# A change to a kernel

A Trainium2 kernel in raw Bass. Each change is traced through the code before it is run; then its result is given, and at the end why.

## The inputs

From the reference program:

~~~python
kernel_name = 'mk_decoder_preln_d1_seqx_r8_90e990'
~~~

The reference program's inputs, by name, type and shape:

~~~text
x: float32 [1, 1024, 128]
ctx_1024: float32 [1, 6404, 128]
L0_attn_down_w: float32 [128, 64]
L0_attn_down_b: float32 [64]
L0_attn_up_w: float32 [64, 128]
L0_attn_up_b: float32 [128]
L0_attn_norm1_w: float32 [64]
L0_attn_norm2_w: float32 [128]
L0_attn_qkv1_w: float32 [32, 96]
L0_attn_qkv1_b: float32 [96]
L0_attn_proj1_w: float32 [32, 32]
L0_attn_proj1_b: float32 [32]
L0_attn_rpb1: float32 [19, 8]
L0_attn_qkv2_w: float32 [32, 96]
L0_attn_qkv2_b: float32 [96]
L0_attn_proj2_w: float32 [32, 32]
L0_attn_proj2_b: float32 [32]
L0_attn_rpb2: float32 [39, 8]
L0_attn_ffn_w1: float32 [128, 256]
L0_attn_ffn_b1: float32 [256]
L0_attn_ffn_w2: float32 [256, 128]
L0_attn_ffn_b2: float32 [128]
L0_xattn_Wq: float32 [128, 128]
L0_ffn_router_w: float32 [128, 8]
L0_ffn_router_b: float32 [8]
L0_ffn_sw1: float32 [128, 256]
L0_ffn_sb1: float32 [256]
L0_ffn_sw2: float32 [256, 128]
L0_ffn_sb2: float32 [128]
L0_ffn_rw1: float32 [8, 128, 256]
L0_ffn_rb1: float32 [8, 256]
L0_ffn_rw2: float32 [8, 256, 128]
L0_ffn_rb2: float32 [8, 128]
~~~

## The kernel

This version passes the check below. Parts that the changes do not touch are left out, as marked.

~~~python
from contextlib import ExitStack
import concourse.bass as bass
from concourse import mybir
F32 = mybir.dt.float32
F32R = mybir.dt.float32r
BF16 = mybir.dt.bfloat16
ALU = mybir.AluOpType
ACT = mybir.ActivationFunctionType
AX = mybir.AxisListType
P = 128
T = 1024
D = 128
NT = T // P
HALVES = 2
TH = NT // HALVES
CH = T // HALVES
DI = 64
C = DI // 2
HD = 4
# ... lines 20 to 25 left out
BRANCHES = (dict(w=10, groups=2, windows=(52, 51)), dict(w=20, groups=4, windows=(27, 25)))
# ... lines 27 to 34 left out
PARTS = (slice(0, FRONT), slice(FRONT, NT))
BIAS_AT = (BRANCHES[1]["w"] * BRANCHES[1]["nh"] * BRANCHES[1]["w"], 0)
BIAS_SEL = BIAS_AT[0] + BRANCHES[0]["w"] * BRANCHES[0]["nh"] * BRANCHES[0]["w"]
BIAS_COLS = BIAS_SEL + 2 * P
BIAS_LOW, BIAS_MASK, BIAS_ROWS = 32, 64, 65
XCOLS = 640
MARGIN = BRANCHES[1]["shift"]
# ... lines 42 to 60 left out
def decoder_layer(nc, x, ctx, first, consts, proj_up, up_w, qkv_w, bias, late, moe_w1, moe_w2,
                  moe_b2, out):
    with ExitStack() as stack:
        def sb(name, shape, dt=F32):
            return stack.enter_context(nc.sbuf_tensor(name, shape, dt))
        def sem(name):
            return stack.enter_context(nc.semaphore(name))
        ps = stack.enter_context(nc.psum_tensor("ps", [P, 8, 512], F32))
        x_sb = sb("x_sb", [P, NT, D])
        first_sb = sb("first_sb", [P, DI + P + P])
        down_sb, ident = first_sb[:, 0:DI + P], first_sb[:, DI + P:DI + 2 * P]
# ... lines 72 to 91 left out
        ident16 = sb("ident16", [P, P], BF16)
        causal16 = sb("causal16", [P, P], BF16)
# ... lines 94 to 120 left out
        hid = sb("hid", [P, 2, NC, CH])
        x1 = [sb(f"x1_{h}", [P, TH, D]) for h in range(2)]
        st2 = [sb(f"st2_{h}", [P, TH, 6]) for h in range(2)]
# ... lines 124 to 130 stand in the diff
        pr = sb("pr", [P, 2, T])
        prT = sb("prT", [P, 2, T])
        nmx = sb("nmx", [P, NT])
# ... lines 134 to 139 stand in the diff
        gt = [sb(f"gt_{h}", [P, TH, E * E]) for h in range(2)]
        eq = [sb(f"eq_{h}", [P, TH, E * E]) for h in range(2)]
        wts = [sb(f"wts_{h}", [P, TH, EX]) for h in range(2)]
        wT = [sb(f"wT_{h}", [EX, CH]) for h in range(2)]
# ... lines 144 to 151 stand in the diff
        w1_lo = sb("w1_lo", [P, EX, HID], F32R)
        with ExitStack() as early:
            hT, sq = [None] * HALVES, [None] * HALVES
            for h in range(HALVES):
                hT[h] = early.enter_context(nc.sbuf_tensor(f"hT_{h}", [P, CH], F32))
                sq[h] = early.enter_context(nc.sbuf_tensor(f"sq_{h}", [P, TH, D], F32))
        xf_hi, xf_lo = [None] * HALVES, [None] * HALVES
# ... lines 159 to 161 left out
        ld_down = sem("ld_down")
        ld_x = [sem("ld_x_0"), sem("ld_x_1")]
        ld_vec = sem("ld_vec")
        ld_proj = sem("ld_proj")
        ld_ctx = sem("ld_ctx")
# ... lines 167 to 170 left out
        ld_moe = sem("ld_moe")
# ... lines 172 to 179 left out
        xf_high_ready = sem("xf_high_ready")
        xf_low_ready = sem("xf_low_ready")
# ... lines 182 to 187 stand in the diff
        pu_ready = sem("pu_ready")
        out_bias_ready = sem("out_bias_ready")
        stats0 = sem("stats0")
        rstd0_ready = sem("rstd0_ready")
# ... lines 192 to 199 left out
        qkv_ps = [sem("qkv10_ps"), sem("qkv20_ps")]
        qkv_act = [sem("qkv10_act"), sem("qkv20_act")]
        half_ready = sem("half_ready")
# ... lines 203 to 206 left out
        wv_ps = [sem("wv10_ps"), sem("wv20_ps")]
# ... lines 208 to 225 left out
        ffn_ps = sem("ffn_ps")
# ... lines 227 to 235 stand in the diff
        g_ready = sem("g_ready")
        v_ps = sem("v_ps")
        v_ready = sem("v_ready")
        s_ps = sem("s_ps")
        max_ready = sem("max_ready")
        p_ready = sem("p_ready")
        pT_ps = sem("pT_ps")
        pT_act = sem("pT_act")
        pT_dve = sem("pT_dve")
        pv_ps = sem("pv_ps")
        x2_ready = sem("x2_ready")
        stats3 = sem("stats3")
        rstd4_ready = sem("rstd4_ready")
        xf_ready = sem("xf_ready")
        xfT_ps = sem("xfT_ps")
        xfT_ready = sem("xfT_ready")
# ... lines 252 to 271 left out
            return ps[:, 4 * h + 1 - b, 0:(HD + 1) * BRANCHES[b]["w"] * BRANCHES[b]["nh"]]
# ... lines 273 to 278 stand in the diff
            return 4 * h + n
# ... lines 280 to 292 stand in the diff
        def _(sp):
            for n, part in enumerate(PARTS):
                sp.dma_start(x_sb[:, part, :], x[:, part, :]).then_inc(ld_x[n], 16)
            sp.dma_start(consts_sb[:], consts).then_inc(ld_vec, 16)
            sp.dma_start(ctx_sb, ctx).then_inc(ld_ctx, 16)
            sp.dma_start(bias_sb, bias).then_inc(ld_bias, 16)
            sp.dma_start(moe_w1_sb[:], moe_w1).then_inc(ld_w1, 16)
            sp.dma_start(late_sb[:], late).then_inc(ld_late, 16)
            sp.dma_start(moe_w2_sb[:], moe_w2).then_inc(ld_moe, 16)
            sp.dma_start(moe_b2_sb[:], moe_b2).then_inc(ld_moe, 16)
# ... lines 303 to 307 left out
            sp.wait_ge(stored, 16 * NT)
        @block.gpsimd
        def _(pool):
            steps = [0]
            def step(ins):
                steps[0] += 1
                ins.then_inc(pool_step, 1)
            def settle():
                pool.wait_ge(pool_step, steps[0])
# ... lines 317 to 320 left out
            def rstd(dst, src, scale, eps, ready):
                step(pool.tensor_scalar(dst, src, scale, eps, ALU.mult, ALU.add))
                settle()
                pool.tensor_tensor(dst, dst, minus_half[:, 0:dst.shape[1]], ALU.pow).then_inc(ready, 1)
            def rstd0_pow(n):
                pool.wait_ge(stats0, PARTS[n].stop)
# ... lines 327 to 332 stand in the diff
                rstd(rstd1[:, PARTS[n]], ss[:, PARTS[n]], 1.0 / DI, 1e-6, rstd1_ready)
            def w1_low(a):
# ... lines 335 to 337 left out
                pool.tensor_tensor(w1_lo[:, e], moe_w1_sb[:, e], w1_hi[:, e].bitcast(F32),
                                   ALU.subtract).then_inc(w1_low_ready, 1)
# ... lines 340 to 344 left out
            def narrow():
                pool.wait_ge(ld_down, 16)
                pool.tensor_copy(ident16[:], ident).then_inc(casts, 1)
                pool.wait_ge(ld_late, 16)
                pool.tensor_copy(causal16[:], causal_sb).then_inc(casts, 1)
# ... lines 350 to 352 left out
            def xs_add(h):
                hs = slice(h * TH, (h + 1) * TH)
                pool.wait_ge(xp_ready, h + 1)
                if h == 0:
                    settle()
                pool.tensor_tensor(xs[:, hs, :], xs[:, hs, :], xp[h][:], ALU.add).then_inc(xs_ready, 1)
# ... lines 359 to 368 stand in the diff
            rstd1_pow(0)
# ... lines 370 to 377 left out
            rstd3_pow(0)
# ... lines 379 to 386 stand in the diff
            src = ps[0:C, 2 + 2 * b:4 + 2 * b, :].rearrange("p a n -> p (a n)")
            if h == 0:
                return winT[b][0:C, a:a + cut], src[:, 0:cut]
            return winT[b][0:C, XCOLS + z + cut:XCOLS + z + T], src[:, cut:T]
        @block.scalar
        def _(act):
            act.dma_start(first_sb[:], first).then_inc(ld_down, 16)
            act.dma_start(qkvw_sb[:], qkv_w).then_inc(ld_qkvw, 16)
            act.dma_start(proj_up_sb[:], proj_up).then_inc(ld_proj, 16)
            act.dma_start(upb_sb[:], up_w).then_inc(ld_proj, 16)
# ... lines 397 to 402 stand in the diff
            def half_copy():
                act.wait_ge(ld_down, 16)
                act.activation(half_ident[:], ident, ACT.Copy, scale=0.5).then_inc(half_ready, 1)
            def bias_split():
                act.wait_ge(ld_bias, 16)
                act.activation(bias_parts[:], bias_sb, ACT.Copy).then_inc(bias_high, 1)
            def window_cols(b, h):
# ... lines 410 to 412 left out
                dst, src = window_part(b, h)
                act.activation(dst, src, ACT.Copy, scale=cols_sb[0:C, V_N1 + b:V_N1 + b + 1]).then_inc(win_ready[b], 1)
            def qkv_copy(b, h):
                br = BRANCHES[b]
                act.wait_ge(qkv_ps[b], h + 1)
                src = ps[:, qkv_bank(b, h), 0:br["w"] * br["cols"]]
                src = src.rearrange("p (i c h) -> p c i h", i=br["w"], c=3 * HD)
                act.activation(qkv[b][h][:], src, ACT.Copy).then_inc(qkv_act[b], 1)
            def k_copy():
                act.wait_ge(k_ps, 1)
                act.activation(kT[:].rearrange("p (a n) -> p a n", a=2), ps[:, 6:8, :], ACT.Copy).then_inc(k_ready, 1)
            def g_copy():
                act.wait_ge(g_ps, 1)
                act.activation(gT[:].rearrange("p (a n) -> p a n", a=2), ps[:, 6:8, :], ACT.Copy,
                               scale=float(D) ** -0.5).then_inc(g_ready, 1)
# ... lines 428 to 446 left out
            def ot_copy(b, h):
# ... lines 448 to 450 left out
                act.activation(ot[b][:], ps[:, bank(h, 1 - b), 0:ot[b].shape[1]], ACT.Copy).then_inc(ot_ready[b], 1)
            def xc20_copy(h):
# ... lines 453 to 455 left out
                at = MARGIN - br["first"][h]
                for a in range(2):
                    src = ps[:, bank(h, 2 + a), :].rearrange("p (i c s) -> p i c s", i=2, s=br["slots"])
                    src = src[:, :, 0:br["chunks"], 0:n]
                    dst = xcT[:, at:at + n * br["w"]].rearrange("p (s c i) -> p i c s", c=br["chunks"], i=4)
                    act.activation(dst[:, 2 * a:2 * a + 2], src, ACT.Identity,
                                   bias=out_bias[:, 0:1]).then_inc(xc20_ready, 1)
# ... lines 463 to 467 left out
            def hT_copy(h):
                act.wait_ge(hT_ps, h + 1)
                act.activation(hT[h][:], ps[:, bank(h, 3), :], ACT.Copy,
                               scale=cols_sb[:, V_N2:V_N2 + 1]).then_inc(hT_ready, 1)
            def ffn_gelu(h, c):
# ... lines 473 to 487 stand in the diff
                    if engine == "act":
# ... lines 489 to 502 stand in the diff
            def wT_copy(h):
                act.wait_ge(wT_ps, h + 1)
                act.activation(wT[h][:], ps[0:EX, bank(h, 2), :], ACT.Copy).then_inc(wT_ready, 1)
            def moe_gelu(h, e, c):
                k = h * EX + e
# ... lines 508 to 513 stand in the diff
            downc_copy()
# ... lines 515 to 520 stand in the diff
            w1_high()
# ... lines 522 to 539 left out
            ffn_gelu(0, 0)
# ... lines 541 to 547 stand in the diff
            softmax(2)
# ... lines 549 to 551 left out
            pT_copy(3)
# ... lines 553 to 565 stand in the diff
            moe_gelu(0, 2, 0)
# ... lines 567 to 580 left out
            moe_gelu(0, 6, 0)
# ... lines 582 to 589 stand in the diff
            moe_gelu(1, 0, 0)
# ... lines 591 to 609 left out
        def _(dve):
            steps = [0]
            def step(ins):
                steps[0] += 1
                ins.then_inc(dve_step, 1)
            def settle():
                dve.wait_ge(dve_step, steps[0])
# ... lines 617 to 631 left out
            def xi_squares(n):
# ... lines 633 to 637 left out
                dve.tensor_tensor(xi[:, part, :], ps[:, 1 - n, 0:tiles * DI].rearrange("p (t n) -> p t n", t=tiles),
                                  spread(rstd0[:, part], 2, DI), ALU.mult).then_inc(xi_taken, 1)
# ... lines 640 to 645 left out
                dve.tensor_reduce(ss[:, part], xi2[:, part, :], AX.X, ALU.add).then_inc(ss_ready, 1)
            def xi_norm(n):
# ... lines 648 to 650 left out
                dve.tensor_tensor(xi2[:, part, :], xi[:, part, :], spread(rstd1[:, part], 2, DI),
                                  ALU.mult).then_inc(xin_ready, 1)
            def window_cols20():
                dve.wait_ge(win_clear, 4)
                dve.wait_ge(win_ps[1], 1)
                dst, src = window_part(1, 0)
                dve.tensor_scalar(dst, src, cols_sb[0:C, V_N1 + 1:V_N1 + 2], None, ALU.mult).then_inc(win_ready[1], 1)
            def bias_low():
                dve.wait_ge(bias_high, 1)
                low = slice(BIAS_LOW, BIAS_MASK)
# ... lines 661 to 666 stand in the diff
                                           ALU.subtract, ALU.mult))
            SHAPE = "p (j i h) -> p j i h"
# ... lines 669 to 678 stand in the diff
                                            spread(q, 1, w), spread(k, 2, w), ALU.mult)
# ... lines 680 to 687 left out
            def window_scores(b, h):
                w = BRANCHES[b]["w"]
                dve.wait_ge(qk_ps[b], h + 1)
                scores = window_sum(b, h).rearrange("p a (j r) -> p a j r", j=w // (b + 1))
# ... lines 692 to 695 left out
                dve.tensor_tensor(rows4, scores, spread(spread(top, 1, w // (b + 1)), 1, b + 1),
                                  ALU.subtract).then_inc(sc_ready[b], 1)
# ... lines 698 to 726 left out
            def xc_add(h):
# ... lines 728 to 731 left out
                at = MARGIN - br["first"][h]
                for a in range(2):
                    chunks = br["chunks"] - a
                    src = ps[:, bank(h, a), :].rearrange("p (i c s) -> p i c s", i=2, s=br["slots"])
                    dst = xcT[:, at:at + (n + 1) * br["w"]]
                    for i in range(2):
                        j = 2 * a + i
                        d = dst[:, j:j + n * br["w"]].rearrange("p (s k) -> p k s", k=br["w"])[:, 0:4 * chunks - 3:4, :]
                        dve.tensor_tensor(d, src[:, i, 0:chunks, 0:n], d, ALU.add).then_inc(xc_ready, 1)
# ... lines 741 to 745 left out
            def xp_norm(h):
                dve.wait_ge(rstd2_ready, h + 1)
                dve.tensor_tensor(sq[h][:], xp[h][:], spread(rstd2[h][:], 2, D), ALU.mult).then_inc(h_ready, 1)
            def moments(src, h, stats):
                for t in range(TH):
                    step(dve.bn_stats(st2[h][:, t, :], src[:, t, :]))
# ... lines 752 to 763 stand in the diff
                dve.tensor_tensor(x1[h][:], ps[:, bank(h, 2), :].rearrange("p (t d) -> p t d", t=TH),
# ... lines 765 to 800 stand in the diff
                step(dve.tensor_tensor(lg[h][:], logits, spread(rows_sb[:, R_RB:R_RB + E], 1, TH), ALU.add))
                settle()
                step(dve.tensor_reduce(lmx[h][:], lg[h][:], AX.X, ALU.max))
                settle()
                dve.tensor_tensor(lg[h][:], lg[h][:], spread(lmx[h][:], 2, E), ALU.subtract).then_inc(lg_ready, 1)
# ... lines 806 to 897 left out
            window_weighted(1, 1, 3)
# ... lines 899 to 905 stand in the diff
            row_max(2)
# ... lines 907 to 924 stand in the diff
# ... lines 925 to 927 left out
# ... lines 928 to 948 stand in the diff
# ... lines 949 to 960 left out
        def _(pe):
            def mm(dst, lhs, rhs, start=True, stop=True):
                return pe.matmul(dst, lhs, rhs, start=start, stop=stop)
            def idle_columns(n):
                pe.wait_ge(cleared, 1)
                zeros = pu[0][:].rearrange("p i d -> p (i d)")
                for _ in range(n):
                    mm(ps[:, 6, :], zeros[:, 0:P], zeros)
# ... lines 969 to 975 stand in the diff
                last.then_inc(xT_ps, 1)
            def xi_rows(n):
                pe.wait_ge(xT_ready, 2)
                pe.wait_ge(downc_ready, 1)
                for t in range(PARTS[n].start, PARTS[n].stop):
                    at = (t - PARTS[n].start) * DI
                    last = mm(ps[:, 1 - n, at:at + DI], xT_sb[:, t * P:(t + 1) * P], downc[:])
# ... lines 983 to 988 stand in the diff
# ... lines 989 to 996 left out
            def qkv_rows(b, h, start=0, stop=None):
# ... lines 998 to 1009 left out
                for i in range(start, stop):
                    for g in range(br["groups"]):
                        last = mm(ps[g * s:(g + 1) * s, qkv_bank(b, h), i * n:(i + 1) * n], cols[:, i, :],
                                  qkvw_sb[:, b, g * n:(g + 1) * n])
                if stop == br["w"]:
# ... lines 1015 to 1021 stand in the diff
                pe.wait_ge(ld_proj, 32)
                pe.wait_ge(ld_vec, 16)
                pe.wait_ge(qkv_act[1], 1)
                for b in range(2):
                    mm(ps[:, 0, 128 * b:128 + 128 * b], projT_sb[:, b, :], up_sb[:, b, :])
                mm(ps[:, 0, 256:257], upb_sb[:], cols_sb[0:DI, V_PB:V_PB + 1]).then_inc(setup_ps, 1)
            def qk_sum(b, h, n):
                banks = window_sum(b, h)
                if n == 0:
# ... lines 1031 to 1039 stand in the diff
                    last = mm(banks[:, a, :], half_ident[:], src[:, 400 * a:400 * a + 400],
# ... lines 1041 to 1043 left out
                if n == 0:
                    pe.wait_ge(bias_ready, 1)
                    k = BIAS_ROWS if h == 0 else BIAS_MASK
                    for a in range(b + 1):
                        at = BIAS_AT[b] + 400 * a
                        mm(banks[:, a, :], bias_parts[0:k, BIAS_SEL + b * P:BIAS_SEL + (b + 1) * P],
                           bias_parts[0:k, at:at + 400], start=False, stop=False)
            def value_sum(b, h, part=0, parts=1):
# ... lines 1052 to 1060 left out
                src = prod[b][:].rearrange("p d (j r) -> p d j r", j=BRANCHES[b]["w"])
                dst = window_out(b, h).rearrange("p (d r) -> p d r", d=HD + 1)
# ... lines 1063 to 1093 left out
            def to_tokens(h):
                pe.wait_ge(xc_ready, 4 * (h + 1))
                pe.wait_ge(xc20_ready, 2 * (h + 1))
                for t in range(TH):
                    at = MARGIN + (h * TH + t) * P
# ... lines 1099 to 1105 left out
            def ffn_hidden(h, c):
                pe.wait_ge(hT_ready, h + 1)
                mm(ps[:, bank(h, c), :], ffn_w1_sb[:, c * P:(c + 1) * P], hT[h][:]).then_inc(ffn_h_ps, 1)
            def ffn_output(h):
                pe.wait_ge(xp_ready, h + 1)
                pe.wait_ge(ffn_h_ready, NC * (h + 1))
                for t in range(TH):
                    for c in range(NC):
# ... lines 1114 to 1144 stand in the diff
                    pe.wait_ge(pT_act, before.count("act"))
                if before.count("dve"):
                    pe.wait_ge(pT_dve, before.count("dve"))
            def p_columns(t, n):
                pe.wait_ge(p_ready, t + 1)
                if t % TH == 0:
                    pe.wait_ge(x1_ready, t // TH + 1)
# ... lines 1152 to 1181 stand in the diff
            def expert_bias(h):
                pe.wait_ge(wT_ready, h + 1)
                pe.wait_ge(ld_moe, 32)
                for t in range(TH):
                    last = mm(ps[:, bank(h, 3), t * D:(t + 1) * D], wT[h][:, t * P:(t + 1) * P], moe_b2_sb[:])
                last.then_inc(b2_ps, 1)
# ... lines 1188 to 1194 stand in the diff
                else:
                    pe.wait_ge(moe_h_ready, NC * (k - 1) + c + 1)
# ... lines 1197 to 1208 stand in the diff
                    pe.wait_ge(moe_taken, TH * (k - 1))
                for t in range(TH):
                    for c in range(NC):
                        last = mm(ps[:, 2 + k % 2, t * D:(t + 1) * D], hid[:, k % 2, c, t * P:(t + 1) * P],
# ... lines 1213 to 1215 left out
            x_columns(0)
# ... lines 1217 to 1222 stand in the diff
            scores_side(0)
# ... lines 1224 to 1258 left out
            ffn_output(0)
# ... lines 1260 to 1266 stand in the diff
            out_project(0, 1)
            scores(2)
# ... lines 1269 to 1278 left out
            h_columns(1)
# ... lines 1280 to 1294 stand in the diff
            output(0, 0)
# ... lines 1296 to 1315 stand in the diff
            hidden(0, 5, 0)
# ... lines 1317 to 1322 left out
            output(0, 5)
# ... lines 1324 to 1330 stand in the diff
            output(0, 7)
# ... lines 1332 to 1361 left out
def kernel(**inputs):
# ... lines 1363 to 1374 left out
    bias = np.zeros((BIAS_ROWS, BIAS_COLS), f)
    for b, (n, br) in enumerate(zip((1, 2), BRANCHES)):
        w, g, nh = br["w"], br["groups"], br["nh"]
        at, sel = BIAS_AT[b], BIAS_SEL + b * P
# ... lines 1379 to 1397 left out
    fold = np.concatenate([slot[:, None] % br["slots"] == np.arange(br["slots"]) for br in BRANCHES], 1).astype(f)
    tri = np.tile(np.tril(np.ones((E, E), f), -1).reshape(1, -1), (P, 1))
    causal = np.triu(np.full((P, P), MASKED, f), 1)
# ... lines 1401 to 1407 stand in the diff
                             attn("up_w").reshape(2, C, D).transpose(1, 0, 2)], 1),
        "up_w": attn("up_w"),
        "qkv_w": np.stack([grouped(n, br["groups"]) for n, br in zip((1, 2), BRANCHES)], 1),
# ... lines 1411 to 1424 left out
~~~

## The check

Each version is built for the chip and then run in the instruction-level simulator with its race detector on. The run must end, and the outputs must be finite and agree with the reference within bounds. A version can fail by a data race, a semaphore race, a deadlock, NaN or inf, wrong values, a read of memory that it has not written, or a refusal by the build. The simulator fills memory that was never written with NaN and refuses most reads of bytes that still belong to an earlier tile.

## Change 1, to the kernel above

~~~diff
--- before.py
+++ after.py
@@ -124,7 +124,7 @@
         mv2 = [sb(f"mv2_{h}", [P, TH, 2]) for h in range(2)]
         rstd3 = [sb(f"rstd3_{h}", [P, TH]) for h in range(2)]
         xl = [sb(f"xl_{h}", [P, TH, D]) for h in range(2)]
-        xlT = [sb(f"xlT_{h}", [P, CH]) for h in range(2)]
+        x1T = [sb(f"x1T_{h}", [P, CH]) for h in range(2)]
         kT = sb("kT", [P, T])
         gT = sb("gT", [P, T])
         v_sb = sb("v_sb", [P, NT, D])
@@ -134,6 +134,8 @@
         den = sb("den", [P, NT])
         rden = sb("rden", [P, NT])
         xfT = [sb(f"xfT_{h}", [P, CH]) for h in range(2)]
+        mv3 = sb("mv3", [P, NT, 2])
+        rstd4 = sb("rstd4", [P, NT])
         lg = [sb(f"lg_{h}", [P, TH, E]) for h in range(2)]
         lmx = [sb(f"lmx_{h}", [P, TH]) for h in range(2)]
         lsum = [sb(f"lsum_{h}", [P, TH]) for h in range(2)]
@@ -144,8 +146,9 @@
         acc = sb("acc", [P, NT, D])
         x2 = [acc[:, h * TH:(h + 1) * TH, :] for h in range(2)]
         xT_sb = acc[:].rearrange("p t d -> p (t d)")
-        ctx_sb = pr[:].rearrange("p a n -> p (a n)")[:, 0:T + 2 * D]
-        ctxT_sb, wqT_sb, wq_sb = ctx_sb[:, 0:T], ctx_sb[:, T:T + D], ctx_sb[:, T + D:T + 2 * D]
+        pr_cols = pr[:].rearrange("p a n -> p (a n)")
+        ctx_sb = pr_cols[:, 0:T + D]
+        ctxT_sb, wqT_sb, wqc = ctx_sb[:, 0:T], ctx_sb[:, T:T + D], pr_cols[:, T + D:T + 2 * D]
         winT = [hid[0:C + 1].rearrange("p a c n -> p (a c n)")[:, 0:HALVES * XCOLS],
                 prT[0:C + 1].rearrange("p a n -> p (a n)")[:, 0:HALVES * XCOLS]]
         w1_hi = sb("w1_hi", [P, EX, HID], F32R)
@@ -182,6 +185,8 @@
         bias_high = sem("bias_high")
         bias_ready = sem("bias_ready")
         xT_ps = sem("xT_ps")
+        wqc_ps = sem("wqc_ps")
+        wqc_ready = sem("wqc_ready")
         xT_ready = sem("xT_ready")
         setup_ps = sem("setup_ps")
         downc_ready = sem("downc_ready")
@@ -227,9 +232,8 @@
         x1_ready = sem("x1_ready")
         stats2 = sem("stats2")
         rstd3_ready = sem("rstd3_ready")
-        xl_ready = sem("xl_ready")
-        xlT_ps = sem("xlT_ps")
-        xlT_ready = sem("xlT_ready")
+        x1T_ps = sem("x1T_ps")
+        x1T_ready = sem("x1T_ready")
         k_ps = sem("k_ps")
         k_ready = sem("k_ready")
         g_ps = sem("g_ps")
@@ -273,6 +277,7 @@
         def qk_parts(h):
             return HD if h == 0 else 2
         W1_CUTS = 3
+        XF_PARTS = ((0, 3), (3, 4))
         def halved(b, h):
             return b == 1 or h == 1
         def bank(h, n):
@@ -280,13 +285,31 @@
         def pT_parts(t):
             if t < 4:
                 return [("act" if t % 2 else "dve", 0, t + 1)]
+            if t < 6:
+                return [("dve", 0, 3), ("act", 3, t + 1)]
             return [("dve", 0, 4), ("act", 4, t + 1)]
+        def pT_bank(t, n):
+            return 2 if t < 4 else 7 if t < 6 or (t, n) == (6, 1) else 4 if t == 6 else 5 + n
+        def value_cols(t):
+            return ps[:, 3, 0:D] if t < 4 else ps[:, 7, 3 * P:4 * P]
+        def xf_place(t):
+            return (3, t + 1) if t < 3 else (2, 0) if t == 3 else (4, t - 4)
         def pT_count(t, engine):
             return sum(e == engine for u in range(t + 1) for e, _, _ in pT_parts(u))
-        def score_banks(t):
+        def score_at(t, a):
             if t < TH:
-                return ps[:, t % 2, :]
-            return ps[:, 4:6, :].rearrange("p a n -> p (a n)")
+                return (t % 2) * 512
+            if t % 2 == 0:
+                return (4 + a) * 512
+            return 6 * 512 if a == 0 else 6 * 512 - P * (t - 3)
+        def score_cols(t):
+            n = P * (t + 1)
+            at = min(score_at(t, a) for a in range(t // 4 + 1))
+            return ps[:].rearrange("p b n -> p (b n)")[:, at:at + n]
+        def key_at(t, k):
+            if t < TH or t % 2 == 0:
+                return k * P
+            return (k - 4) * P if k >= 4 else (k + t - 3) * P
         def parts_before(t):
             return sum(len(pT_parts(u)) for u in range(t))
         @block.sync
@@ -327,6 +350,8 @@
                 rstd(rstd0[:, PARTS[n]], mv[:, PARTS[n], 1], 1.0, 1e-5, rstd0_ready)
             def xs_begin():
                 pool.wait_ge(ld_vec, 16)
+                for n in range(2):
+                    pool.wait_ge(ld_x[n], 16)
                 step(pool.tensor_tensor(xs[:], x_sb[:], spread(rows_sb[:, R_B2:R_B2 + D], 1, NT), ALU.add))
             def rstd1_pow(n):
                 pool.wait_ge(ss_ready, n + 1)
@@ -359,10 +384,9 @@
             def rstd3_pow(h):
                 pool.wait_ge(stats2, TH * (h + 1))
                 rstd(rstd3[h][:], mv2[h][:, :, 1], 1.0, 1e-5, rstd3_ready)
-            def rstd4_pow(h):
-                pool.wait_ge(xl_ready, TH * (h + 1))
-                pool.wait_ge(stats3, TH * (h + 1))
-                rstd(rstd3[h][:], mv2[h][:, :, 1], 1.0, 1e-5, rstd4_ready)
+            def rstd4_pow(t):
+                pool.wait_ge(stats3, t + 1)
+                rstd(rstd4[:, t:t + 1], mv3[:, t, 1:2], 1.0, 1e-5, rstd4_ready)
             rstd0_pow(0)
             rstd0_pow(1)
             xs_begin()
@@ -379,8 +403,14 @@
             rstd2_pow(1)
             xs_add(1)
             rstd4_pow(0)
+            rstd4_pow(1)
+            rstd4_pow(2)
+            rstd4_pow(3)
             rstd3_pow(1)
-            rstd4_pow(1)
+            rstd4_pow(4)
+            rstd4_pow(5)
+            rstd4_pow(6)
+            rstd4_pow(7)
         def window_part(b, h):
             a, z = BRANCHES[b]["first"]
             cut = BRANCHES[b]["windows"][0] * BRANCHES[b]["w"] - a
@@ -397,6 +427,9 @@
             def downc_copy():
                 act.wait_ge(setup_ps, 1)
                 act.activation(downc[:], ps[:, 7, 0:DI], ACT.Copy).then_inc(downc_ready, 1)
+            def wqc_copy():
+                act.wait_ge(wqc_ps, 1)
+                act.activation(wqc, ps[:, 7, DI:DI + P], ACT.Copy).then_inc(wqc_ready, 1)
             def xT_copy(a):
                 act.wait_ge(xT_ps, a + 1)
                 act.activation(xT_sb[:, a * 512:(a + 1) * 512], ps[:, 2 + a, :], ACT.Copy).then_inc(xT_ready, 1)
@@ -473,15 +506,17 @@
                 act.wait_ge(ffn_h_ps, h * NC + c + 1)
                 act.activation(ffn_hid[h][:, c, :], ps[:, bank(h, c), :], ACT.Gelu,
                                bias=cols_sb[:, V_B1 + c:V_B1 + c + 1]).then_inc(ffn_h_ready, 1)
-            def xlT_copy(h):
-                act.wait_ge(xlT_ps, h + 1)
-                act.activation(xlT[h][:], ps[:, bank(h, 3), :], ACT.Copy).then_inc(xlT_ready, 1)
+            def x1T_copy(h):
+                act.wait_ge(x1T_ps, h + 1)
+                act.activation(x1T[h][:], ps[:, bank(h, 3), :], ACT.Copy).then_inc(x1T_ready, 1)
             def softmax(t):
+                h = t // TH
                 act.wait_ge(max_ready, t + 1)
                 if t >= 2:
                     act.wait_ge(pT_ps, parts_before(t - 1))
                 n = P * (t + 1)
-                act.activation(pr[:, t % 2, 0:n], score_banks(t)[:, 0:n], ACT.Exp, bias=nmx[:, t:t + 1],
+                act.activation(pr[:, t % 2, 0:n], score_cols(t), ACT.Exp, bias=nmx[:, t:t + 1],
+                               scale=rstd3[h][:, t % TH:t % TH + 1],
                                accum_out=den[:, t:t + 1]).then_inc(p_ready, 1)
             def pT_copy(t):
                 for n, (engine, a, z) in enumerate(pT_parts(t)):
@@ -489,14 +524,23 @@
                         act.wait_ge(pT_ps, parts_before(t) + n + 1)
                         if t >= 2:
                             act.wait_ge(pv_ps, t - 1)
-                        act.activation(prT[:, t % 2, a * P:z * P], ps[:, bank(t // TH, 2), 0:(z - a) * P],
+                        else:
+                            act.wait_ge(qkv_ps[1], HALVES)
+                        act.activation(prT[:, t % 2, a * P:z * P], ps[:, pT_bank(t, n), 0:(z - a) * P],
                                        ACT.Copy).then_inc(pT_act, 1)
             def xfT_copy(h):
-                act.wait_ge(xfT_ps, h + 1)
-                act.activation(xfT[h][:], ps[:, bank(h, 2), :], ACT.Copy).then_inc(xfT_ready, 1)
-            def xf_high(h):
-                act.wait_ge(xfT_ready, h + 1)
-                act.activation(xf_hi[h][:], xfT[h][:], ACT.Copy).then_inc(xf_high_ready, 1)
+                for n, (a, z) in enumerate(XF_PARTS):
+                    act.wait_ge(xfT_ps, h * TH + z)
+                    at, k = xf_place(h * TH + a)
+                    act.activation(xfT[h][:, a * P:z * P], ps[:, at, k * P:(k + z - a) * P],
+                                   ACT.Copy).then_inc(xfT_ready, 1)
+            def xf_high(h, n):
+                a, z = XF_PARTS[n]
+                act.wait_ge(xfT_ps, h * TH + z)
+                act.wait_ge(ffn_ps, h + 1)
+                at, k = xf_place(h * TH + a)
+                act.activation(xf_hi[h][:, a * P:z * P], ps[:, at, k * P:(k + z - a) * P],
+                               ACT.Copy).then_inc(xf_high_ready, 1)
             def router_exp(h):
                 act.wait_ge(lg_ready, h + 1)
                 act.activation(lg[h][:], lg[h][:], ACT.Exp).then_inc(lexp_ready, 1)
@@ -508,6 +552,8 @@
                 act.wait_ge(moe_h_ps, k * NC + c + 1)
                 if k >= 2:
                     act.wait_ge(moe_ps, k - 1)
+                else:
+                    act.wait_ge(qkv_ps[0], HALVES)
                 i = V_EB1 + e * NC + c
                 act.activation(hid[:, k % 2, c, :], ps[:, c, :], ACT.Gelu,
                                bias=cols_sb[:, i:i + 1]).then_inc(moe_h_ready, 1)
@@ -515,6 +561,7 @@
             xT_copy(0)
             xT_copy(1)
             half_copy()
+            wqc_copy()
             k_copy()
             bias_split()
             g_copy()
@@ -541,7 +588,7 @@
             ffn_gelu(0, 1)
             ot_copy(0, 1)
             ot_copy(1, 1)
-            xlT_copy(0)
+            x1T_copy(0)
             xc20_copy(1)
             softmax(0)
             softmax(1)
@@ -553,13 +600,14 @@
             hT_copy(1)
             ffn_gelu(1, 0)
             ffn_gelu(1, 1)
+            xf_high(0, 0)
+            xf_high(0, 1)
             xfT_copy(0)
-            xf_high(0)
             moe_gelu(0, 0, 0)
             moe_gelu(0, 0, 1)
             router_exp(0)
             moe_gelu(0, 1, 0)
-            xlT_copy(1)
+            x1T_copy(1)
             moe_gelu(0, 1, 1)
             wT_copy(0)
             softmax(4)
@@ -582,8 +630,9 @@
             moe_gelu(0, 6, 1)
             moe_gelu(0, 7, 0)
             moe_gelu(0, 7, 1)
+            xf_high(1, 0)
+            xf_high(1, 1)
             xfT_copy(1)
-            xf_high(1)
             moe_gelu(0, 8, 0)
             moe_gelu(0, 8, 1)
             router_exp(1)
@@ -661,6 +710,7 @@
                 dve.tensor_tensor(bias_parts[low, 0:BIAS_SEL], bias_sb[low, 0:BIAS_SEL],
                                   bias_parts[low, 0:BIAS_SEL].bitcast(F32), ALU.subtract).then_inc(bias_ready, 1)
             def xn_tiles():
+                dve.wait_ge(rstd0_ready, 2)
                 dve.wait_ge(stats0, NT)
                 for t in range(NT):
                     step(dve.tensor_scalar(xn[:, t, :], x_sb[:, t, :], mv[:, t, 0:1], rstd0[:, t:t + 1],
@@ -669,10 +719,9 @@
             def window_product(b, h, d):
                 br = BRANCHES[b]
                 w, nh = br["w"], br["nh"]
-                if d == 0:
-                    dve.wait_ge(qkv_act[b], h + 1)
-                    if h:
-                        dve.wait_ge(wv_ps[b], h)
+                dve.wait_ge(qkv_act[b], h + 1)
+                if h:
+                    dve.wait_ge(wv_ps[b], h)
                 q = qkv[b][h][:, d]
                 k = qkv[b][h][:, HD + d]
                 product = dve.tensor_tensor(prod[b][:, d, :].rearrange(SHAPE, i=w, h=nh),
@@ -752,12 +801,6 @@
                 settle()
                 for t in range(TH):
                     dve.bn_aggr(mv2[h][:, t, :], st2[h][:, t, :]).then_inc(stats, 1)
-            def layernorm(src, h, stats, rstd_ready, ready):
-                dve.wait_ge(stats, TH * (h + 1))
-                dve.wait_ge(rstd_ready, h + 1)
-                for t in range(TH):
-                    dve.tensor_scalar(xl[h][:, t, :], src[:, t, :], mv2[h][:, t, 0:1], rstd3[h][:, t:t + 1],
-                                      ALU.subtract, ALU.mult).then_inc(ready, 1)
             def x1_moments(h):
                 dve.wait_ge(ffn_ps, h + 1)
                 dve.wait_ge(xs_ready, h + 1)
@@ -765,36 +808,50 @@
                                   xs[:, h * TH:(h + 1) * TH, :], ALU.add).then_inc(x1_ready, 1)
                 dve.wait_ge(x1_ready, h + 1)
                 moments(x1[h], h, stats2)
-            def x1_norm(h):
-                layernorm(x1[h], h, stats2, rstd3_ready, xl_ready)
             def row_max(t):
+                h = t // TH
                 dve.wait_ge(s_ps, t + 1)
-                dve.tensor_reduce(nmx[:, t:t + 1], score_banks(t)[:, 0:P * (t + 1)], AX.X, ALU.max,
-                                  negate=True).then_inc(max_ready, 1)
+                step(dve.tensor_reduce(nmx[:, t:t + 1], score_cols(t), AX.X, ALU.max, negate=True))
+                settle()
+                dve.wait_ge(rstd3_ready, h + 1)
+                dve.tensor_tensor(nmx[:, t:t + 1], nmx[:, t:t + 1], rstd3[h][:, t % TH:t % TH + 1],
+                                  ALU.mult).then_inc(max_ready, 1)
             def pT_copy(t):
                 for n, (engine, a, z) in enumerate(pT_parts(t)):
                     if engine == "dve":
                         dve.wait_ge(pT_ps, parts_before(t) + n + 1)
                         if t >= 2:
                             dve.wait_ge(pv_ps, t - 1)
+                        else:
+                            dve.wait_ge(qkv_ps[1], HALVES)
                         dve.tensor_copy(prT[:, t % 2, a * P:z * P],
-                                        ps[:, bank(t // TH, 2), 0:(z - a) * P]).then_inc(pT_dve, 1)
+                                        ps[:, pT_bank(t, n), 0:(z - a) * P]).then_inc(pT_dve, 1)
             def x2_tile(t):
                 h = t // TH
                 dve.wait_ge(p_ready, t + 1)
                 step(dve.reciprocal(rden[:, t:t + 1], den[:, t:t + 1]))
                 settle()
                 dve.wait_ge(pv_ps, t + 1)
-                dve.scalar_tensor_tensor(x2[h][:, t % TH, :], ps[:, bank(h, 3), 0:D], rden[:, t:t + 1],
+                dve.scalar_tensor_tensor(x2[h][:, t % TH, :], value_cols(t), rden[:, t:t + 1],
                                          x1[h][:, t % TH, :], ALU.mult, ALU.add).then_inc(x2_ready, 1)
-            def x2_moments(h):
-                dve.wait_ge(x2_ready, TH * (h + 1))
-                moments(x2[h], h, stats3)
-            def x2_norm(h):
-                layernorm(x2[h], h, stats3, rstd4_ready, xf_ready)
-            def xf_low(h):
-                dve.wait_ge(xf_high_ready, h + 1)
-                dve.tensor_tensor(xf_lo[h][:], xfT[h][:], xf_hi[h][:].bitcast(F32), ALU.subtract).then_inc(xf_low_ready, 1)
+            def x2_moments(t):
+                h = t // TH
+                dve.wait_ge(x2_ready, t + 1)
+                step(dve.bn_stats(st2[h][:, t % TH, :], x2[h][:, t % TH, :]))
+                settle()
+                dve.bn_aggr(mv3[:, t, :], st2[h][:, t % TH, :]).then_inc(stats3, 1)
+            def x2_norm(t):
+                h = t // TH
+                dve.wait_ge(stats3, t + 1)
+                dve.wait_ge(rstd4_ready, t + 1)
+                dve.tensor_scalar(xl[h][:, t % TH, :], x2[h][:, t % TH, :], mv3[:, t, 0:1], rstd4[:, t:t + 1],
+                                  ALU.subtract, ALU.mult).then_inc(xf_ready, 1)
+            def xf_low(h, n):
+                a, z = XF_PARTS[n]
+                dve.wait_ge(xf_high_ready, 2 * h + n + 1)
+                at, k = xf_place(h * TH + a)
+                dve.tensor_tensor(xf_lo[h][:, a * P:z * P], ps[:, at, k * P:(k + z - a) * P],
+                                  xf_hi[h][:, a * P:z * P].bitcast(F32), ALU.subtract).then_inc(xf_low_ready, 1)
             def router_logits(h):
                 dve.wait_ge(lg_ps, h + 1)
                 logits = ps[:, bank(h, 3), 0:TH * E].rearrange("p (t e) -> p t e", t=TH)
@@ -899,7 +956,6 @@
             value_add(1, 1)
             x1_moments(0)
             window_values(1, 1)
-            x1_norm(0)
             row_max(0)
             row_max(1)
             xc_add(1)
@@ -907,18 +963,24 @@
             pT_copy(0)
             row_max(3)
             x2_tile(0)
+            x2_moments(0)
             xp_add(1)
             pT_copy(2)
             x2_tile(1)
+            x2_moments(1)
             x2_tile(2)
+            x2_moments(2)
             xp_norm(1)
             x2_tile(3)
-            x2_moments(0)
+            x2_moments(3)
             x2_norm(0)
-            xf_low(0)
+            x2_norm(1)
+            x2_norm(2)
+            x2_norm(3)
+            xf_low(0, 0)
+            xf_low(0, 1)
             x1_moments(1)
             router_logits(0)
-            x1_norm(1)
             router(0)
             row_max(4)
             acc_begin(0)
@@ -928,21 +990,28 @@
             row_max(5)
             moe_add(0, 2)
             x2_tile(4)
+            x2_moments(4)
             pT_copy(5)
             row_max(6)
             moe_add(0, 3)
             x2_tile(5)
+            x2_moments(5)
             pT_copy(6)
             row_max(7)
             moe_add(0, 4)
             x2_tile(6)
+            x2_moments(6)
             pT_copy(7)
             x2_tile(7)
-            x2_moments(1)
+            x2_moments(7)
             moe_add(0, 5)
-            x2_norm(1)
             moe_add(0, 6)
-            xf_low(1)
+            x2_norm(4)
+            x2_norm(5)
+            x2_norm(6)
+            x2_norm(7)
+            xf_low(1, 0)
+            xf_low(1, 1)
             router_logits(1)
             moe_add(0, 7)
             router(1)
@@ -969,7 +1038,12 @@
             def centre():
                 pe.wait_ge(ld_down, 16)
                 mm(ps[:, 7, 0:DI], down_sb[:, DI:DI + P], down_sb[:, 0:DI]).then_inc(setup_ps, 1)
+            def query_centre():
+                pe.wait_ge(ld_down, 16)
+                pe.wait_ge(ld_ctx, 16)
+                mm(ps[:, 7, DI:DI + P], wqT_sb, down_sb[:, DI:DI + P]).then_inc(wqc_ps, 1)
             def x_columns(a):
+                pe.wait_ge(ld_down, 16)
                 pe.wait_ge(ld_x[a], 16)
                 for t in range(4 * a, 4 * a + 4):
                     last = pe.transpose(ps[:, 2 + a, (t % 4) * P:(t % 4 + 1) * P], x_sb[:, t, :], ident)
@@ -983,6 +1057,8 @@
                 last.then_inc(xi_ps, 1)
             def keys(a):
                 pe.wait_ge(ld_ctx, 16)
+                pe.wait_ge(downc_ready, 1)
+                pe.wait_ge(wqc_ready, 1)
                 last = mm(ps[:, 6 + a, :], wqT_sb, ctxT_sb[:, a * 512:(a + 1) * 512])
                 if a == 1:
                     last.then_inc(k_ps, 1)
@@ -1015,7 +1091,7 @@
                     last.then_inc(qkv_ps[b], 1)
             def scores_side(a):
                 pe.wait_ge(k_ready, 1)
-                last = mm(ps[:, 6 + a, :], wq_sb, kT[:, a * 512:(a + 1) * 512])
+                last = mm(ps[:, 6 + a, :], wqc, kT[:, a * 512:(a + 1) * 512])
                 if a == 1:
                     last.then_inc(g_ps, 1)
             def proj_up():
@@ -1031,9 +1107,9 @@
                     pe.wait_ge(qkv_act[b], h + 1)
                     if b == 1 and h == 0:
                         pe.wait_ge(win_ready[0], 2)
-                        pe.wait_ge(half_ready, 1)
                     if b == 1 and h == 1:
                         pe.wait_ge(v_ready, 1)
+                pe.wait_ge(half_ready, 1)
                 pe.wait_ge(qk_ready[b], n + 1 if h == 0 else HD + 1)
                 src = prod[b][:, n, :]
                 for a in range(b + 1):
@@ -1114,31 +1190,30 @@
                         last = mm(ps[:, bank(h, 2), t * D:(t + 1) * D], ffn_hid[h][:, c, t * P:(t + 1) * P],
                                   ffn_w2_sb[:, c, :], start=(c == 0), stop=(c == NC - 1))
                 last.then_inc(ffn_ps, 1)
-            def xl_columns(h):
-                pe.wait_ge(xl_ready, TH * (h + 1))
+            def x1_columns(h):
+                pe.wait_ge(x1_ready, h + 1)
                 for t in range(TH):
-                    last = pe.transpose(ps[:, bank(h, 3), t * P:(t + 1) * P], xl[h][:, t, :], ident)
-                last.then_inc(xlT_ps, 1)
-            def scores(t):
+                    last = pe.transpose(ps[:, bank(h, 3), t * P:(t + 1) * P], x1[h][:, t, :], ident)
+                last.then_inc(x1T_ps, 1)
+            def scores(t, a=0):
                 h = t // TH
                 if t % TH == 0:
-                    pe.wait_ge(xlT_ready, h + 1)
+                    pe.wait_ge(x1T_ready, h + 1)
                     pe.wait_ge(ffn_h_ready, NC * (h + 1))
                 if t == 0:
                     pe.wait_ge(g_ready, 1)
                     pe.wait_ge(casts, 2)
-                back = 2 if h == 0 else 1
-                if t % TH >= back:
-                    pe.wait_ge(p_ready, t - back + 1)
-                q = xlT[h][:, (t % TH) * P:(t % TH + 1) * P]
-                for a in range(t // 4 + 1):
-                    n = min(512, P * (t + 1) - a * 512)
-                    dst = score_banks(t)[:, a * 512:a * 512 + n]
-                    diagonal = a == t // 4
-                    last = mm(dst, q, gT[:, a * 512:a * 512 + n], stop=not diagonal)
-                    if diagonal:
-                        last = mm(dst[:, n - P:n], ident16[:], causal16[:], start=False)
-                last.then_inc(s_ps, 1)
+                if t % TH >= 2:
+                    pe.wait_ge(p_ready, t - 1 + a)
+                q = x1T[h][:, (t % TH) * P:(t % TH + 1) * P]
+                n = min(512, P * (t + 1) - a * 512)
+                at = score_at(t, a) % 512
+                dst = ps[:, score_at(t, a) // 512, at:at + n]
+                diagonal = a == t // 4
+                last = mm(dst, q, gT[:, a * 512:a * 512 + n], stop=not diagonal)
+                if diagonal:
+                    last = mm(dst[:, n - P:n], ident16[:], causal16[:], start=False)
+                    last.then_inc(s_ps, 1)
             def columns_copied(t, n):
                 before = [e for u in range(t) for e, _, _ in pT_parts(u)] + [e for e, _, _ in pT_parts(t)[:n]]
                 if before.count("act"):
@@ -1152,30 +1227,34 @@
                 columns_copied(t, n)
                 _, a, z = pT_parts(t)[n]
                 for k in range(a, z):
-                    last = pe.transpose(ps[:, bank(t // TH, 2), (k - a) * P:(k - a + 1) * P],
-                                        pr[:, t % 2, k * P:(k + 1) * P], ident)
+                    last = pe.transpose(ps[:, pT_bank(t, n), (k - a) * P:(k - a + 1) * P],
+                                        pr[:, t % 2, key_at(t, k):key_at(t, k) + P], ident)
                 last.then_inc(pT_ps, 1)
             def values(t):
                 columns_copied(t, len(pT_parts(t)))
+                if t == 0:
+                    pe.wait_ge(v_ready, 1)
                 if t % TH:
                     pe.wait_ge(x2_ready, t)
                 for k in range(t + 1):
-                    last = mm(ps[:, bank(t // TH, 3), 0:D], prT[:, t % 2, k * P:(k + 1) * P], v_sb[:, k, :],
+                    last = mm(value_cols(t), prT[:, t % 2, k * P:(k + 1) * P], v_sb[:, k, :],
                               start=(k == 0), stop=(k == t))
                 last.then_inc(pv_ps, 1)
-            def xf_columns(h):
-                pe.wait_ge(xf_ready, TH * (h + 1))
-                for t in range(TH):
-                    last = pe.transpose(ps[:, bank(h, 2), t * P:(t + 1) * P], xl[h][:, t, :], ident)
-                last.then_inc(xfT_ps, 1)
+            def xf_columns(t):
+                pe.wait_ge(xf_ready, t + 1)
+                if t == 4:
+                    columns_copied(7, 0)
+                at, n = xf_place(t)
+                pe.transpose(ps[:, at, n * P:(n + 1) * P], xl[t // TH][:, t % TH, :], ident).then_inc(xfT_ps, 1)
             def router_logits(h):
-                pe.wait_ge(xfT_ready, h + 1)
+                pe.wait_ge(xfT_ready, 2 * (h + 1))
                 pe.wait_ge(ld_late, 16)
                 for t in range(TH):
                     last = mm(ps[:, bank(h, 3), t * E:(t + 1) * E], xfT[h][:, t * P:(t + 1) * P], router_sb)
                 last.then_inc(lg_ps, 1)
             def weight_rows(h):
                 pe.wait_ge(wts_ready, h + 1)
+                pe.wait_ge(xf_low_ready, 2 * (h + 1))
                 for t in range(TH):
                     last = pe.transpose(ps[0:EX, bank(h, 2), t * P:(t + 1) * P], wts[h][:, t, :], ident)
                 last.then_inc(wT_ps, 1)
@@ -1188,7 +1267,7 @@
             def hidden(h, e, c):
                 k = h * EX + e
                 if e == 0:
-                    pe.wait_ge(xf_low_ready, h + 1)
+                    pe.wait_ge(xf_high_ready, 2 * (h + 1))
                 if k == 0:
                     pe.wait_ge(w1_low_ready, W1_CUTS)
                     pe.wait_ge(p_ready, TH)
@@ -1197,12 +1276,15 @@
                 cols = slice(c * P, (c + 1) * P)
                 mm(ps[:, c, :], w1_hi[:, e, cols], xf_hi[h][:], stop=False)
                 mm(ps[:, c, :], w1_lo[:, e, cols], xf_hi[h][:], start=False, stop=False)
+                if e == 0:
+                    pe.wait_ge(xf_low_ready, 2 * (h + 1))
                 mm(ps[:, c, :], w1_hi[:, e, cols], xf_lo[h][:], start=False).then_inc(moe_h_ps, 1)
             def output(h, e):
                 k = h * EX + e
                 pe.wait_ge(moe_h_ready, NC * (k + 1))
                 if k == 0:
                     pe.wait_ge(wT_ready, 1)
+                    pe.wait_ge(ld_moe, 32)
                 elif k == 1:
                     pe.wait_ge(acc_start, 1)
                 else:
@@ -1217,6 +1299,7 @@
             x_columns(1)
             xi_rows(0)
             xi_rows(1)
+            query_centre()
             keys(0)
             keys(1)
             channels(1, 0)
@@ -1260,7 +1343,7 @@
             value_sum(1, 1, 0, 2)
             value_sum(1, 1, 1, 2)
             out_columns(1, 1)
-            xl_columns(0)
+            x1_columns(0)
             out_project(1, 1)
             scores(0)
             scores(1)
@@ -1280,15 +1363,21 @@
             ffn_hidden(1, 0)
             ffn_hidden(1, 1)
             xf_columns(0)
+            xf_columns(1)
+            xf_columns(2)
+            xf_columns(3)
             ffn_output(1)
             router_logits(0)
             hidden(0, 0, 0)
             hidden(0, 0, 1)
             hidden(0, 1, 0)
             hidden(0, 1, 1)
-            xl_columns(1)
+            x1_columns(1)
             hidden(0, 2, 0)
-            scores(4)
+            scores(4, 0)
+            scores(4, 1)
+            scores(5, 0)
+            scores(5, 1)
             weight_rows(0)
             hidden(0, 2, 1)
             expert_bias(0)
@@ -1296,20 +1385,21 @@
             p_columns(4, 0)
             output(0, 1)
             p_columns(4, 1)
-            scores(5)
             output(0, 2)
             values(4)
             hidden(0, 3, 0)
             hidden(0, 3, 1)
             p_columns(5, 0)
-            scores(6)
+            scores(6, 0)
+            scores(6, 1)
             p_columns(5, 1)
             output(0, 3)
             values(5)
             hidden(0, 4, 0)
             p_columns(6, 0)
             hidden(0, 4, 1)
-            scores(7)
+            scores(7, 0)
+            scores(7, 1)
             p_columns(6, 1)
             output(0, 4)
             values(6)
@@ -1324,7 +1414,10 @@
             output(0, 6)
             hidden(0, 7, 0)
             hidden(0, 7, 1)
-            xf_columns(1)
+            xf_columns(4)
+            xf_columns(5)
+            xf_columns(6)
+            xf_columns(7)
             hidden(0, 8, 0)
             hidden(0, 8, 1)
             router_logits(1)
@@ -1401,7 +1494,7 @@
     w2 = np.concatenate([moe("rw2"), moe("sw2")[None]], 0)
     arrays = {
         "x": a["x"][0].reshape(NT, P, D).transpose(1, 0, 2),
-        "ctx": np.concatenate([a["ctx_1024"][0, :T].T, a["L0_xattn_Wq"].T, a["L0_xattn_Wq"]], 1),
+        "ctx": np.concatenate([a["ctx_1024"][0, :T].T, a["L0_xattn_Wq"].T], 1),
         "first": np.concatenate([attn("down_w"), (np.eye(P) - 1.0 / P).astype(f), np.eye(P, dtype=f)], 1),
         "consts": np.concatenate([np.tile(rows, (P, 1)), cols], 1),
         "proj_up": np.stack([np.stack([np.tile(attn(f"proj{n}_w").T, (1, 4)) for n in (1, 2)], 1),
~~~

### Trace

1. Hunks in order.
 - `xlT` becomes `x1T`; `mv3` [P,8,2] and `rstd4` [P,8] are added.
 - `ctx_sb` shrinks to T+D columns; `wqc` takes columns 1152:1280 of `pr`.
 - Semaphores `wqc_ps`, `wqc_ready`, `x1T_ps`, `x1T_ready` are added; the `xl`/`xlT` ones go.
 - `pT_bank`, `value_cols`, `xf_place`, `score_at`, `score_cols` set new PSUM places in banks 2 to 7; `XF_PARTS` splits the tiles and `key_at` gives columns of `pr`.
 - Pool: `xs_begin` waits on `ld_x`; `rstd4_pow` goes per tile.
 - Scalar: `wqc_copy`, `x1T_copy`, a scaled `softmax`, split `xf_high`/`xfT_copy`, extra `qkv_ps` waits.
 - Vector: no `layernorm`; `row_max` multiplies by `rstd3`; per-tile `x2_moments` and `x2_norm`; `xf_low` reads PSUM.
 - Tensor: `query_centre`, `x1_columns`, split `scores`, per-tile `xf_columns`, moved waits, new issue order. Host: `ctx` loses `Wq`.

2. Algebra. The old score was layernorm(x1) times `gT`. Now `mm(ps[:, 7, DI:DI + P], wqT_sb, down_sb[:, DI:DI + P])` gives Wq·C, with C = I − 1/P symmetric. `mm(..., wqc, kT...)` then gives C·Wqᵀ·kT, so x1 times `gT` is the centred score. The rstd enters through `scale=rstd3[h]...` and through `nmx` = −max·rstd; rstd is positive, so the maximum stays the maximum. The masked entries are scaled too; the value of `MASKED` is not printed.

3. Who writes `wqc`? The DMA fills `pr` columns 0:1152, and the host array is 1024+128 wide, which agrees. `wqc_copy` fills 1152:1280. `keys` waits `wqc_ready` before `scores_side` reads it on the same queue. `softmax(1)` overwrites columns 1024:1280, but `scores(0)` waits `g_ready`, so both readers are done.

4. Bank 7 early. `centre` writes 0:64 and `downc_copy` reads it. `query_centre` does not wait for `downc_ready` itself, but `xi_rows`, before it, does. `keys(1)` overwrites the bank after `wqc_ready`. Scalar order is `half_copy`, `wqc_copy`, `k_copy`: no cycle.

5. `x1_columns(0)` writes bank 3 after `x1_ready` 1, one step earlier than before. That increment follows `ffn_ps` 1, so PE had passed `hT_ready` 1 and the `hT_copy(0)` read of bank 3 is over. `xc20_copy(0)` is finished too, by the wait in `to_tokens(0)`. `scores(0)` waits `x1T_ready` before `values(0)` can reuse 0:128.

6. `row_max(t)`: the reduce is a step, `settle()` waits for it, then `rstd3_ready` h+1, then the in-place multiply increments `max_ready`. Same-engine read after write is therefore covered. Scalar's read of `rstd3` follows `max_ready`. `rstd3` is no longer overwritten, since `rstd4` has its own buffer.

7. Score places for the second half.
 - t=4: banks 4 and 5, flat 2048:2688.
 - t=5: a=0 at 3072, a=1 at 2816; columns 2816:3584, keys 4,5 first. `key_at(5,4)`=0 and `key_at(5,0)`=256 agree.
 - t=6: 2048:2944, natural order.
 - t=7: a=1 at 2560, a=0 at 3072; `key_at(7,0)`=512 agrees.
 
 No matmul output crosses a bank. Only the a=1 call increments `s_ps`; matmuls complete in program order by the Trainium skill's TensorE page, so a=0 is done as well.

8. Does t overwrite t−2 or t−1 too early? `scores(6,0)` waits `p_ready` 5, and bank 4 belonged to t=4. `scores(6,1)` waits 6, and its 2560:2944 overlaps t=4 and t=5, both read. `scores(7,0)` waits 6 for bank 6; `scores(7,1)` waits 7 for bank 5. For t=5 there is no wait: bank 6 was freed by `x1_ready` 2, which `x1_columns(1)` took, and 2816:3072 is disjoint from t=4's 2560:2688.

9. That last place shares bank 5: PE may write columns 256:512 while Vector's `row_max(4)` reads 0:128. The PSUM page calls two engines on one bank and quadrant a collision on the chip, whatever the columns. The same pattern returns in bank 7, where `p_columns(5, 0)` writes 0:384 while `x2_tile(4)` may read 384:512, and in bank 3 for `router_logits(0)` against `xf_low(0, 0)`. By bytes they are disjoint. Whether the check's detector counts whole banks is not stated, so this stays an open risk.

10. Transposes of p. t=4: parts 3 and 2 blocks in bank 7, 0:384. t=5: 3 and 3. t=6: part 0 has 4 blocks in bank 4 after `p_ready` 7; part 1 has 3 in bank 7. t=7: banks 5 and 6 after `p_ready` 8. Each part waits `columns_copied`. `value_cols` at 384:512 never meets a transpose. `xf_columns(4)` writes bank 4 after `columns_copied(7, 0)`, which covers the copy of (6,0).

11. xf, first half: tiles 0..2 at bank 3 columns 128:512, tile 3 at bank 2 columns 0:128. `xf_place(0)`=(3,1) with three blocks, `xf_place(3)`=(2,0). `xf_columns(0)` waits `xf_ready` 1, which follows `x2_tile(3)` on Vector. `values(3)` had taken `columns_copied`, so bank 2 is free. Counts: `xfT_ps` 3, 4 then 7, 8; `xf_high_ready` 1..4; `xfT_ready` 2, 4. All are met.

12. Who may overwrite those PSUM reads? `router_logits(0)` writes bank 3 at the bottom, TH*E columns, after `xfT_ready` 2. `weight_rows(0)` writes bank 2 after `xf_low_ready` 2, and `expert_bias(0)` writes bank 3 after that on PE. The second half has bank 4, untouched later in the lines shown.

13. `xf_hi`/`xf_lo` probably lie over `hT`/`sq` (the lines are left out). `ffn_ps` h+1 orders `xf_high` after the `hT[h]` reads. `xf_low` has one PSUM input and one SBUF input, which is legal.

14. `hidden` starts on `xf_high_ready` and takes `xf_low_ready` before its third matmul. Its accumulation in banks 0 and 1 is not cut by another start, since PE issues in order.

15. Deadlock, first half. Vector's `x2_norm(0)` needs `rstd4_ready` 1; Pool gets there after `xs_add(1)`, fed by `xp_add(1)` earlier on Vector. `rstd3_pow(1)` follows `rstd4_pow(3)`, needing `stats3` 4, done by `x2_moments(3)` before `x1_moments(1)`. `row_max(4)` then finds `rstd3_ready` 2.

16. Deadlock, second half. `scores(5)` moved earlier and adds no wait. `p_columns(5, 1)` needs Vector's `pT_copy(5)`, behind `moe_add(0, 2)` and `x2_tile(4)`, whose `output(0, 2)` and `values(4)` precede it on PE. `x2_norm(4)` sits behind `moe_add(0, 6)`; `output(0, 6)` precedes `xf_columns(4)`. Scalar's `xf_high(1, 0)` follows `moe_gelu(0, 7, 1)`, whose `hidden` also comes before. No cycle.

17. `x2_moments(t)` reuses `st2[h]`; the earlier aggregation is finished by `rstd3_ready`. `rstd(rstd4[:, t:t + 1], mv3[:, t, 1:2], ...)` has [P,1] shapes throughout. The added `qkv_ps` waits ask for HALVES = 2, one increment per half. Growth is 96 bytes per partition.

18. Weighing. No byte is found read before its write or overwritten early, and no wait lacks its increment. The riskiest access is `scores(5, 1)` into bank 5 beside t=4's scores: bytes are kept apart by `6 * 512 - P * (t - 3)`, the bank is not. The forecast is a pass, with a bank conflict as the chief alternative.

Verdict before the run: it passes the check (chance of passing: 70 in 100).

### Result

The version failed with a data race.

~~~text
PsumBankConflict: PSUM bank conflict (core 0): DVE READ(ps) and the earlier Activation READ(ps) both use PSUM bank 3, partitions 0-31, and nothing orders them: the earlier instruction is Activation instruction #66 and engine DVE is only synchronized with Activation instructions through #64.
Prior Instruction I-299 : ACT Activation wait:S[xfT_ps]>=3 out=[dt.float32@xfT_0_set:[[512, 128], [1, 384]]] in=[dt.float32@ps_set+1664:[[4096, 128], [1, 384]], 0, 1, 0] func=ActivationFunctionType.Copy  update:S[xfT_ready]++1
Current Instruction I-749 : DVE TensorTensor wait:S[xf_high_ready]>=1 out=[dt.float32r@xf_lo_0_set:[[512, 128], [1, 384]]] in=[dt.float32@ps_set+1664:[[4096, 128], [1, 384]], dt.float32@xf_hi_0_set:[[512, 128], [1, 384]]] op=AluOpType.subtract  update:S[xf_low_ready]++1
~~~

## Trying a fix

The message pairs two reads of bank 3, partitions 0-31: Activation's part 0 of `xfT_copy(0)` (instruction #66) and Vector's `xf_low(0, 0)`. The latter waits only for `xf_high_ready` 1; Vector knows Activation through #64, but the copy follows both `xf_high` calls. The new PSUM operand in `xf_low` set this off: `xf_low` formerly read `xfT`. It must also wait for its part's `xfT_ready`. Byte-disjoint bank sharing needs order too: `router_logits(0)` against `xf_low(0, 0)`; tile 7's transpose against `xf_high(1, 0)`; `scores(5, 1)` against tile 4's readers; bank 7 transposes against `x2_tile`. Waiting early for `p_ready` 5 would deadlock, because `softmax(4)` follows `wT_copy(0)`, which needs `weight_rows(0)`. Therefore `scores(5, 1)` moves behind `p_columns(4, 1)`, and tile 7 moves to bank 5.

~~~diff
--- before.py
+++ after.py
@@ -294,5 +294,5 @@
             return ps[:, 3, 0:D] if t < 4 else ps[:, 7, 3 * P:4 * P]
         def xf_place(t):
-            return (3, t + 1) if t < 3 else (2, 0) if t == 3 else (4, t - 4)
+            return (3, t + 1) if t < 3 else (2, 0) if t == 3 else (4, t - 4) if t < 7 else (5, 0)
         def pT_count(t, engine):
             return sum(e == engine for u in range(t + 1) for e, _, _ in pT_parts(u))
@@ -850,4 +850,5 @@
                 a, z = XF_PARTS[n]
                 dve.wait_ge(xf_high_ready, 2 * h + n + 1)
+                dve.wait_ge(xfT_ready, 2 * h + n + 1)
                 at, k = xf_place(h * TH + a)
                 dve.tensor_tensor(xf_lo[h][:, a * P:z * P], ps[:, at, k * P:(k + z - a) * P],
@@ -1204,5 +1205,5 @@
                     pe.wait_ge(g_ready, 1)
                     pe.wait_ge(casts, 2)
-                if t % TH >= 2:
+                if t % TH + a >= 2:
                     pe.wait_ge(p_ready, t - 1 + a)
                 q = x1T[h][:, (t % TH) * P:(t % TH + 1) * P]
@@ -1226,4 +1227,6 @@
                     pe.wait_ge(x1_ready, t // TH + 1)
                 columns_copied(t, n)
+                if pT_bank(t, n) == 7:
+                    pe.wait_ge(x2_ready, t)
                 _, a, z = pT_parts(t)[n]
                 for k in range(a, z):
@@ -1249,4 +1252,5 @@
             def router_logits(h):
                 pe.wait_ge(xfT_ready, 2 * (h + 1))
+                pe.wait_ge(xf_low_ready, 2 * h + 1)
                 pe.wait_ge(ld_late, 16)
                 for t in range(TH):
@@ -1378,5 +1382,4 @@
             scores(4, 1)
             scores(5, 0)
-            scores(5, 1)
             weight_rows(0)
             hidden(0, 2, 1)
@@ -1386,4 +1389,5 @@
             output(0, 1)
             p_columns(4, 1)
+            scores(5, 1)
             output(0, 2)
             values(4)
~~~

The reported reads become ordered by `xfT_ready`, part by part, and the other shared banks gain an order or a separate place. The new waits ask for `x2_ready` 5 and 6 only after `values(4)` and `values(5)`, and for `p_ready` 5 after `p_columns(4, 0)` has already taken it, so no cycle appears. Left-out lines around the tile copies and a further hidden bank pair or SBUF overlap remain the risks; a pass is moderately likely. Chance of passing: 72 in 100.

The patched version passed the check.

The pass confirms that `dve.wait_ge(xfT_ready, 2 * h + n + 1)` cures the reported pair; no chip ran it. The other hunks were not tested alone. "It must also wait" is too strong: an order the other way round, with the copy waiting for `xf_low`, would serve too. Given up, among other things, are the early place of `scores(5, 1)` and the freedom of `xf_low` to run before the copy. The `x2_ready` wait adds nothing for tile 4.

## Why change 1 failed

The Trainium skill's PSUM page decides it: two engines on one bank and quadrant collide, a Scalar read against a Vector read included, so no data hazard is needed. Before the change Vector took this operand from SBUF, where a Scalar read and a Vector read do no harm to each other. By that page a chip is exposed too: overlapping reads raise `PSUM_COLLISION` (status 1004) and mostly return wrong data. Whether these overlap in time there was not run.

The trace in hindsight. Step 12 went wrong. It asked only "Who may overwrite those PSUM reads?", assuming two readers need no order. Step 11 had the counts of `xfT_ps`, `xf_high_ready` and `xfT_ready`; setting them beside the Scalar call order shows the pair.

Step 9 knew the bank rule but left it open with "Whether the check's detector counts whole banks is not stated". For this pair of reads the message settles it: the conflict is named by bank and partitions, not by bytes.

Step 9's three pairs look unordered in the failing code; they were not run to a message. The patched version orders all three.

Step 12's "untouched later" also misses a write: `xf_high(1, 0)` reads bank 4 after `xfT_ps` 7, while `xf_columns(7)` may write it at `xf_place(7)` = (4, 3). The patched version puts tile 7 in bank 5.

To carry over. When an operand moves from SBUF to PSUM, or from one PSUM bank to another, list every other engine's access to that bank and quadrant, reads included, and find the semaphore that orders each pair; disjoint columns or two plain reads do not close it.
